# A change to a kernel

A Trainium2 kernel in Tile. Each change is traced through the code before it is run; then its result is given, and at the end why.

## The inputs

From the reference program:

~~~python
kernel_name = 'mk_gnn_resnorm_d2_gnn_r16_d9120f'
def setup_inputs(seed: int=0):
    np.random.seed(seed)
    _w = jnp.asarray
    def _rec_inputs():
        import jax
        import jax.numpy as jnp
        _gk = jax.random.key(seed)
        x = -0.0003713 + 1 * jax.random.normal(jax.random.fold_in(_gk, 1), (6250, 256), jnp.float32)
        src = jax.random.randint(jax.random.fold_in(_gk, 2), (100000,), 0, 6250, jnp.int32)
        dst = jnp.minimum((6250 * jax.random.uniform(jax.random.fold_in(_gk, 3), (100000,)) ** 2.0).astype(jnp.int32), 99999)
        _o = jnp.argsort(dst, stable=True)
        src = src[_o]
        dst = dst[_o]
        edge_type_8 = jax.random.randint(jax.random.fold_in(_gk, 12), (100000,), 0, 8, jnp.int32)
        return (x, src, dst, edge_type_8)
    x, src, dst, edge_type_8 = _rec_inputs()
    def _L0_gnn_setup():
        import jax, jax.numpy as jnp
        import numpy as np
        N, E, D, R, L = (3125, 15625, 256, 8, 3)
        key = jax.random.key(seed)
        k = jax.random.split(key, 7)
        scale = 1.0 / np.sqrt(D)
        x = jax.random.normal(k[0], (N, D), dtype=jnp.float32)
        edge_index = jax.random.randint(k[1], (2, E), 0, N, dtype=jnp.int64)
        edge_type = jax.random.randint(k[2], (E,), 0, R, dtype=jnp.int64)
        W_rel = jax.random.normal(k[3], (L, R, D, D), dtype=jnp.float32) * scale
        W_root = jax.random.normal(k[4], (L, D, D), dtype=jnp.float32) * scale
        bias = jax.random.normal(k[5], (L, D), dtype=jnp.float32) * 0.02
        return {'x': x, 'edge_index': edge_index, 'edge_type': edge_type, 'W_rel': W_rel, 'W_root': W_root, 'bias': bias}
    _L0_gnn_all = _L0_gnn_setup()
    _L0_gnn_in = {k: v for k, v in _L0_gnn_all.items() if k in ('W_rel', 'W_root', 'bias')}
    del _L0_gnn_all
    def _L1_gnn_setup():
        import jax, jax.numpy as jnp
        import numpy as np
        N, IN_CH, HEADS, OUT_CH, E = (3125, 256, 4, 64, 50000)
        key = jax.random.key(seed)
        k1, k2, k3, k4, k5 = jax.random.split(key, 5)
        x = jax.random.normal(k1, (N, IN_CH), dtype=jnp.float32)
        edge_index = jax.random.randint(k2, (2, E), 0, N, dtype=jnp.int64)
        bw = float(np.sqrt(6.0 / (IN_CH + HEADS * OUT_CH)))
        ba = float(np.sqrt(6.0 / (HEADS + OUT_CH)))
        weight = jax.random.uniform(k3, (IN_CH, HEADS * OUT_CH), jnp.float32, -bw, bw)
        attn_l = jax.random.uniform(k4, (HEADS, OUT_CH), jnp.float32, -ba, ba)
        attn_r = jax.random.uniform(k5, (HEADS, OUT_CH), jnp.float32, -ba, ba)
        return {'x': x, 'edge_index': edge_index, 'weight': weight, 'attn_l': attn_l, 'attn_r': attn_r}
    _L1_gnn_all = _L1_gnn_setup()
    _L1_gnn_in = {k: v for k, v in _L1_gnn_all.items() if k in ('weight', 'attn_l', 'attn_r')}
    del _L1_gnn_all
    return {'x': x, 'src': src, 'dst': dst, 'edge_type_8': edge_type_8, 'L0_gnn_W_rel': _L0_gnn_in['W_rel'], 'L0_gnn_W_root': _L0_gnn_in['W_root'], 'L0_gnn_bias': _L0_gnn_in['bias'], 'L1_gnn_weight': _L1_gnn_in['weight'], 'L1_gnn_attn_l': _L1_gnn_in['attn_l'], 'L1_gnn_attn_r': _L1_gnn_in['attn_r']}
~~~

## The kernel

This version passes the check below. Parts that the changes do not touch are left out, as marked.

~~~python
import math
from contextlib import ExitStack
import concourse.bass as bass
import concourse.tile as tile
from concourse import bass_isa, mybir
from concourse.bass import ds
from concourse.masks import make_identity
from concourse._compat import with_exitstack
F32 = mybir.dt.float32
I32 = mybir.dt.int32
BF16 = mybir.dt.bfloat16
AF = mybir.ActivationFunctionType
ALU = mybir.AluOpType
AX = mybir.AxisListType
PSUM = bass.MemoryType.PSUM
DRAM = bass.MemoryType.DRAM
DVE = mybir.EngineType.DVE
P = 128
EPS = 1e-5
GT = 4
# ... lines 21 to 35 stand in the diff
LEAD = 6
GWIN = 256
# ... lines 38 to 44 stand in the diff
        self.CH = (self.T + P - 1) // P
        self.W = []
        for c in range(self.CH * P // WB):
            f = min(1.0, (c + 1) * WB * P / E)
            step = 2.0 * N * f / E
# ... lines 50 to 61 stand in the diff
        return self.reach(range(self.TH, tm)) & self.reach(range(tm, self.T))
    def order(self):
        g = [list(range(k, min(k + GT, self.T))) for k in range(self.TH, self.T, GT)][::-1]
        a = [[t for t in k if t >= self.TM] for k in g if k[-1] >= self.TM]
        b = [[t for t in k if t < self.TM] for k in g if k[0] < self.TM]
        n = max(1, len(b) - LEAD)
        seq, k = [], 0
        for i, g in enumerate(b):
            while k < len(a) and k * n <= i * len(a):
                seq.append((0, a[k]))
                k += 1
            seq.append((1, g))
        return seq + [(0, g) for g in a[k:]]
    def hot_high(self, t):
        return self.N * ((P * (t + 1) + NEAR) / self.E) ** 2
    def hot_low(self, t):
        return self.N * (max(0, P * t - NEAR) / self.E) ** 2 - 1.0
    def hot_tiles(self, n):
        return [t for t in range(self.TH)
                if self.hot_low(t) - 0.01 <= n <= self.hot_high(t) + 0.01]
    def high(self, t):
        return max(self.N * ((P * (t + 1) + MARGIN) / self.E) ** 2, 127.0)
    def low(self, t):
        return self.N * (max(0.0, P * t - MARGIN) / self.E) ** 2 - 1.0
# ... lines 86 to 99 left out
    bias: bass.AP,
    weight: bass.AP,
    attn_l: bass.AP,
    attn_r: bass.AP,
    out: bass.AP,
):
    nc = tc.nc
    N, D = x.shape
    E = src.shape[0]
# ... lines 109 to 115 stand in the diff
    const = ctx.enter_context(tc.tile_pool(name="const", bufs=1))
    dram = ctx.enter_context(tc.tile_pool(name="dram", bufs=1, space=DRAM))
    xs = [x] + [dram.tile([N, D], F32, name=f"x{l}") for l in range(1, L)]
    xb = [None] + [dram.tile([N, 3 * D // 2], F32, name=f"xb{l}") for l in range(1, L)]
    flag = const.tile([1, 1], I32, name="flag")
    fast(tc, const, pl, x, xs, xb, src, dst, edge_type, w_rel, w_root, bias, weight,
         attn_l, attn_r, out, flag)
    bad = nc.values_load(flag[0:1, 0:1], min_val=0, max_val=6 * T + P)
    with tc.If(bad > 0):
        general(tc, x, src, dst, edge_type, w_rel, w_root, bias, weight, attn_l, attn_r, out)
def fast(tc, const, pl, x, xs, xb, src, dst, edge_type, w_rel, w_root, bias, weight,
         attn_l, attn_r, out, flag):
    nc = tc.nc
    N, D = x.shape
    E = src.shape[0]
    L, R = w_rel.shape[0], w_rel.shape[1]
    H, DH = attn_l.shape
    KC = D // P
    NT, T, CH, WMAX = pl.NT, pl.T, pl.CH, pl.WMAX
    KR = KC * R
    with ExitStack() as top:
        tab = top.enter_context(tc.tile_pool(name="tab", bufs=1))
        ident = tab.tile([P, P], F32, name="ident")
        idx = tab.tile([P, CH * P], I32, name="idx")
        key = tab.tile([P, CH * P], F32, name="key")
        pos = tab.tile([1, CH * P], I32, name="pos")
        iota_p = tab.tile([P, 1], F32, name="iota_p")
        eps = tab.tile([P, 1], F32, name="eps")
        bias_b = tab.tile([P, L, D], F32, name="bias_b")
        w1x = tab.tile([P, KC, D + 2 * H], F32, name="w1x")
        altab = tab.tile([P, NT, H], F32, name="altab")
        al3 = tab.tile([P, 3, NT, H], BF16, name="al3")
        ga = tab.tile([P, NT, H], F32, name="ga")
# ... lines 149 to 155 stand in the diff
        hl = tab.tile([P, pl.TH], F32, name="hl")
        dram = top.enter_context(tc.tile_pool(name="lanes", bufs=1, space=DRAM))
        lane = dram.tile([NT * P], I32, name="lane")
        with tc.tile_pool(name="ps_p", bufs=2, space=PSUM) as ps_p:
            tables(tc, pl, ps_p, src, dst, edge_type, ident, idx, key, pos, iota, iota_p,
                   lane, hk, hl, hif, dt, flag, R, H)
        y = dram.tile([NT * P, D], F32, name="y")
        with ExitStack() as s:
            wp = s.enter_context(tc.tile_pool(name="wp", bufs=1))
            sp = s.enter_context(tc.tile_pool(name="sp", bufs=1))
            xp = s.enter_context(tc.tile_pool(name="xp", bufs=3))
            ps_w = s.enter_context(tc.tile_pool(name="ps_w", bufs=4, space=PSUM))
            ps_d = s.enter_context(tc.tile_pool(name="ps_d", bufs=2, space=PSUM))
            ps_t = s.enter_context(tc.tile_pool(name="ps_t", bufs=1, space=PSUM))
            S = [sp.tile([P, KR, n * P + PAD], F32, name=f"S{f}") for f, n in enumerate(NS)]
            hold = {j: sp.tile([P, D], F32, name=f"hold{j}") for j in sorted(pl.shared(pl.TM))}
            nc.vector.memset(eps, EPS)
            for t in S:
                nc.scalar.memzero(t)
            nc.sync.dma_start(bias_b, bias.rearrange("l d -> (l d)").partition_broadcast(P))
            with tc.tile_pool(name="fold", bufs=2) as fp:
                fold_weights(tc, fp, w1x, weight, attn_l, attn_r)
            def load_w(l):
                q = nc.sync if l else nc.scalar
                wr = wp.tile([P, KC, R, D], F32, name="wr")
                wo = wp.tile([P, KC, D], F32, name="wo")
                for k in range(KC):
                    q.dma_start(
# ... lines 184 to 194 stand in the diff
                    with ExitStack() as u:
# ... lines 196 to 203 stand in the diff
        with tc.manual_schedule():
            attention(tc, pl, opn, A, al3, ga, hif, dt, yT0, iota, ident, eps, w1x, altab, y, out, H)
def tables(tc, pl, ps_t, src, dst, edge_type, ident, idx, key, pos, iota, iota_p, lane, hk, hl,
           hif, dt, flag, R, H):
    nc = tc.nc
    E, NT, T, CH, WMAX = pl.E, pl.NT, pl.T, pl.CH, pl.WMAX
    TF = E // P
    with tc.tile_pool(name="prep", bufs=1) as prep:
        make_identity(nc, ident)
        row = prep.tile([P, iota.shape[1]], F32, name="row")
        nc.gpsimd.iota(row, pattern=[[1, iota.shape[1]]], base=0, channel_multiplier=0,
                       allow_small_or_imprecise_dtypes=True)
        nc.gpsimd.iota(iota_p, pattern=[[0, 1]], base=0, channel_multiplier=1,
                       allow_small_or_imprecise_dtypes=True)
        tn = prep.tile([P, CH], F32, name="tn")
        nc.gpsimd.iota(tn, pattern=[[P, CH]], base=0, channel_multiplier=1,
                       allow_small_or_imprecise_dtypes=True)
        nc.scalar.copy(iota, row)
        raw, flt = [], []
        for i, (a, eng) in enumerate(((src, nc.sync), (dst, nc.scalar), (edge_type, nc.sync))):
# ... lines 224 to 229 left out
            if TF < T:
                eng.dma_start(r[n:n + 1, CH - 1], a[E - P:E].unsqueeze(0))
# ... lines 232 to 236 left out
            raw.append(r)
            flt.append(prep.tile([P, CH, P], F32, name=f"flt{i}"))
        sf, df, tf = flt
        parts = [(max(0, CH - 2), CH)]
        while parts[-1][0]:
            parts.append((max(0, parts[-1][0] - 4), parts[-1][0]))
        def turned(o, f, c0, c1):
            pt = ps_t.tile([P, 4 * P], F32, name="pt")
            for c in range(c0, c1):
                nc.tensor.transpose(pt[:, (c - c0) * P:(c - c0 + 1) * P], f[:, c], ident)
            nc.vector.tensor_copy(o[:, c0 * P:c1 * P], pt[:, :(c1 - c0) * P])
        for c0, c1 in parts:
            nc.vector.tensor_copy(sf[:, c0:c1], raw[0][:, c0:c1])
            turned(idx, sf, c0, c1)
        wm = prep.tile([P, CH], F32, name="wm")
        for b, w in enumerate(pl.W):
# ... lines 253 to 256 left out
        lim = float(pl.N) / float(E) ** 2
# ... lines 258 to 261 left out
        nc.vector.tensor_tensor(most, most, wm, ALU.subtract)
# ... lines 263 to 272 left out
        at = prep.tile([P, CH], F32, name="at")
# ... lines 274 to 279 left out
        def place(o, c0, c1):
            m0, m1 = pl.TM // P, (pl.TM + P - 1) // P
# ... lines 282 to 285 left out
            if m0 < m1 and c0 <= m0 < c1:
# ... lines 287 to 289 left out
                nc.vector.tensor_scalar(m, tn[:, m0:m1], float(pl.TM) - 0.5, None, op0=ALU.is_gt)
                nc.vector.tensor_tensor(up, up, o[:, m0:m1], ALU.subtract)
                nc.vector.scalar_tensor_tensor(o[:, m0:m1], up, m, o[:, m0:m1],
                                               op0=ALU.mult, op1=ALU.add)
        for c0, c1 in parts:
            nc.vector.tensor_copy(df[:, c0:c1], raw[1][:, c0:c1])
            nc.scalar.copy(tf[:, c0:c1], raw[2][:, c0:c1])
            nc.vector.tensor_reduce(lo[:, c0:c1], df[:, c0:c1], AX.X, ALU.min)
            nc.vector.tensor_tensor(
                sf[:, c0:c1], df[:, c0:c1],
                lo[:, c0:c1].unsqueeze(2).to_broadcast([P, c1 - c0, P]), ALU.subtract)
# ... lines 301 to 303 left out
            turned(key, sf, c0, c1)
# ... lines 305 to 308 left out
            for c in range(c0, c1):
                nc.tensor.matmul(pr[0:1, (c - c0) * P:(c - c0 + 1) * P], posf[:, c:c + 1], ident,
                                 start=True, stop=True)
            nc.vector.tensor_copy(pos[0:1, c0 * P:c1 * P], pr[0:1, :(c1 - c0) * P])
        ht = prep.tile([P, P], F32, name="ht")
        hi_i = prep.tile([P, pl.TH], I32, name="hi_i")
        nc.vector.scalar_tensor_tensor(ht, df[:, 0], 512.0, tf[:, 0], op0=ALU.mult, op1=ALU.add)
        ph = ps_t.tile([P, 4 * P], F32, name="pt")
        nc.tensor.transpose(ph[:, :P], ht, ident)
        nc.tensor.transpose(ph[:, P:2 * P], df[:, 0], ident)
        nc.vector.tensor_copy(dt, ph[:, P:P + NT])
        hn_i = prep.tile([P, NT], I32, name="hn_i")
        nc.vector.tensor_scalar(hn_i, idx[:, :NT], 7, None, op0=ALU.arith_shift_right)
        nc.vector.tensor_copy(hif, hn_i)
        nc.vector.tensor_scalar(hi_i, idx[:, :pl.TH], 7, None, op0=ALU.arith_shift_right)
        nc.vector.tensor_copy(hl, hi_i)
        nc.vector.scalar_tensor_tensor(hk, hl, float(R), ph[:, :pl.TH], op0=ALU.mult, op1=ALU.add)
        nc.vector.tensor_scalar(hi_i, idx[:, :pl.TH], P - 1, None, op0=ALU.bitwise_and)
        nc.vector.tensor_copy(hl, hi_i)
        if TF < T:
            nc.vector.memset(key[:P - (E - TF * P), T - 1:T], -1.0)
# ... lines 330 to 336 left out
        nc.vector.tensor_tensor(a, hi, lo, ALU.subtract)
# ... lines 338 to 356 left out
        nc.vector.tensor_scalar(b, tn, float(pl.TH) - 0.5, None, op0=ALU.is_lt)
# ... lines 358 to 368 left out
def fold_weights(tc, mp, w1x, weight, attn_l, attn_r):
    nc = tc.nc
    D = weight.shape[0]
    H, DH = attn_l.shape
    KC = D // P
    nc.sync.dma_start(w1x[:, :, :D], weight.rearrange("(k p) e -> p k e", p=P))
    for i, a in enumerate((attn_r, attn_l)):
        t = mp.tile([P, GT, D], F32, name="msg")
        ab, pr = t[:, 0], t[:, 1:1 + KC]
        nc.sync.dma_start(ab, a.rearrange("h d -> (h d)").partition_broadcast(P))
        nc.vector.tensor_tensor(pr, w1x[:, :, :D], ab.unsqueeze(1).to_broadcast([P, KC, D]),
                                ALU.mult)
# ... lines 381 to 387 stand in the diff
    KC = D // P
    R = wr.shape[2]
    NT = pl.NT
    LAST = N - (NT - 1) * P
    NG = len(groups)
    table = xs[l]
    done = ([], [])
    late = {j for f, j in ready if f == 0}
    def rows(j):
        return P if j < NT - 1 else LAST
    def onehot(i):
        g = groups[i][1]
        w = R * pl.W[g[0] // WB]
        oh = op.tile([P, GT, R * pl.WMAX], BF16 if l else F32, name="oh")
        nc.vector.tensor_tensor(
            oh[:, :len(g), :w], iota[:, :w].unsqueeze(1).to_broadcast([P, len(g), w]),
            key[:, g[0]:g[-1] + 1].unsqueeze(2).to_broadcast([P, len(g), w]), ALU.is_equal)
        return oh
    def places(i):
        f, g = groups[i]
        _, v = nc.values_load_multi_w_load_instructions(
            pos[0:1, g[0]:g[-1] + 1], engines=[DVE], min_val=0, max_val=NS[f] * P - 1,
            skip_runtime_bounds_check_because="a remainder of the ring's size")
        return v
    def gather(i):
        g = groups[i][1]
        msg = mp.tile([P, GT, 3 * D // 2 if l else D], F32, name="msg")
        for q, t in enumerate(g):
            nc.gpsimd.indirect_dma_start(
                out=msg[:, q, :], out_offset=None, in_=xb[l] if l else table,
                in_offset=bass.IndirectOffsetOnAxis(ap=idx[:, t:t + 1], axis=0))
        return msg
    def windows(i, msg, oh):
        g = groups[i][1]
        w = R * pl.W[g[0] // WB]
# ... lines 423 to 425 left out
        for n, (q, t) in enumerate(reversed(list(enumerate(g)))):
# ... lines 427 to 429 left out
            for k in range(KC):
                if l == 0:
                    nc.tensor.matmul(pw[:, k * w:(k + 1) * w], msg[:, q, k * P:(k + 1) * P],
                                     oh[:, q, :w], start=True, stop=True)
                    continue
# ... lines 435 to 439 left out
            res.append((q, t, pw))
        return res
    def add(i, wins, vals):
        f, g = groups[i]
        n = NS[f]
        W = pl.W[g[0] // WB]
        for q, t, pw in wins:
            a, b = pl.touched(t)
            o = S[f][:, :, ds(vals[q], W)]
            ins = nc.vector.tensor_tensor(
                o, o, pw.rearrange("p (a b) -> p a b", b=W), ALU.add)
            for j in done[f][-n:]:
                assert j > b
                if all((j - m) % n for m in range(a, b + 1)):
                    tc.declare_no_dep(ins.ins, group=f"used{l}_{f}_{j}",
                                      reason="the window lies in other node tiles of the ring")
            for h, j in ready:
                assert (h != f or j <= b or j in done[f]
                        or j % n not in [m % n for m in range(a, b + 1)])
    def load_rows(j):
        n = rows(j)
        t = xp.tile([P, D], F32, name="xin", bufs=3)
# ... lines 462 to 465 left out
    xres = {}
    def load_residual(j):
        n = rows(j)
        t = xres[j] = xp.tile([P, D], F32, name="xres", bufs=2)
# ... lines 470 to 472 left out
    def turn(t, xT=None):
        pt = ps_t.tile([P, 4 * P], F32, name="pt")
        for k in range(KC):
            nc.tensor.transpose(pt[:, k * P:(k + 1) * P], t[:, k * P:(k + 1) * P], ident)
        if xT is None:
            xT = xp.tile([P, KC, P], F32, name="xT", bufs=4)
        nc.scalar.copy(xT.rearrange("p k n -> p (k n)"), pt[:, :D])
        return xT
    def fold(f, j):
        n = NS[f]
        if j % n == 0 and j:
            nc.vector.tensor_tensor(S[f][:, :, :PAD], S[f][:, :, :PAD], S[f][:, :, n * P:],
                                    ALU.add)
            nc.vector.memset(S[f][:, :, n * P:], 0.0)
    def cols(f, j):
        at = (j % NS[f]) * P
        return S[f][:, :, at:at + P]
    def dense(f, j, xT):
        pd = ps_d.tile([P, 512], F32, name="pd")
        s = cols(f, j)
        for k in range(KC if xT is not None else 0):
            nc.tensor.matmul(pd[:, :D], xT[:, k], wo[:, k], start=(k == 0), stop=False)
            yield
        for k in range(KC):
            for r in range(R):
                i = nc.tensor.matmul(pd[:, :D], s[:, k * R + r], wr[:, k, r],
                                     start=(xT is None and k == r == 0), stop=(k == KC - 1 and r == R - 1))
                tc.add_to_no_dep_group(f"used{l}_{f}_{j}", i.ins)
                if k < KC - 1 or r < R - 1:
                    yield
        done[f].append(j)
        fin.append((f, j, pd))
# ... lines 505 to 510 stand in the diff
            nc.vector.tensor_copy(hold[j], pd[:, :D])
            return
        if j in hold:
            nc.vector.tensor_tensor(pd[:, :D], pd[:, :D], hold[j], ALU.add)
        nc.vector.tensor_tensor(pd[:, :D], pd[:, :D], bias_b[:, l], ALU.add)
        if not final:
            h = xp.tile([P, D], F32, name="h", bufs=2)
            nc.scalar.activation(h, pd[:, :D], AF.Relu)
# ... lines 519 to 531 stand in the diff
        st = xp.tile([P, 6], F32, name="st")
        mv = xp.tile([P, 2], F32, name="mv")
        rs = xp.tile([P, 1], F32, name="rs")
        nc.vector.bn_stats(st, z)
        nc.vector.bn_aggr(mv, st)
        nc.scalar.activation(rs, mv[:, 1:2], AF.Sqrt, bias=eps)
        nc.vector.reciprocal(rs, rs)
        yt = xp.tile([P, 3 * D // 2], F32, name="yt", bufs=2)[:, :D]
        nc.vector.tensor_scalar(yt, z, mv[:, 0:1], rs, op0=ALU.subtract, op1=ALU.mult)
        nc.sync.dma_start(y[j * P:(j + 1) * P, :], yt)
        return yt
    def logits(j, yt):
        if j == 0:
            turn(yt, yT0)
            return
        if prepared:
            opn.append(j)
        yT = turn(yt)
        pt = ps_t.tile([P, 4 * P], F32, name="pt")
        for k in range(KC):
            nc.tensor.matmul(pt[:, :H], yT[:, k], w1x[:, k, D + H:D + 2 * H],
                             start=(k == 0), stop=(k == KC - 1))
# ... lines 554 to 561 stand in the diff
                if t not in lows:
                    lows[t] = hp.tile([P, P], BF16, name="low", bufs=LOWS)
                    nc.vector.tensor_scalar(lows[t], iota[:, :P], hl[:, t:t + 1], None,
                                            op0=ALU.is_equal)
                    gone = list(lows)[:-LOWS]
                    assert not any(u in gone for _, u in pairs[m:] + [k[:2] for k in made])
                oh = hp.tile([P, NT * R], BF16, name="sel", bufs=SELS)
                nc.vector.tensor_scalar(oh, iota[:, :NT * R], float(512 * n), hk[:, t:t + 1],
                                        op0=ALU.add, op1=ALU.is_equal)
                made.append((n, t, oh))
            if m >= SELS - 2:
                n, t, oh = made.pop(0)
                tiles = pl.hot_tiles(n)
                if t == tiles[0]:
                    pc = ps_d.tile([P, 512], F32, name="pd")
                nc.tensor.matmul(pc[:, :NT * R], lows[t], oh, start=(t == tiles[0]),
                                 stop=(t == tiles[-1]))
                if t == tiles[-1]:
                    nc.scalar.copy(A[:, :, n * R:(n + 1) * R],
                                   pc[:, :NT * R].rearrange("p (j r) -> p j r", r=R))
                    nc.vector.tensor_reduce(top[:, n:n + 1], pc[:, :NT * R], AX.X, ALU.max)
            yield
        most = hp.tile([P, 2], F32, name="most")
        nc.vector.tensor_reduce(most[:, 0:1], top, AX.X, ALU.max)
        nc.vector.tensor_scalar(most[:, 0:1], most[:, 0:1], 256.5, None, op0=ALU.is_gt)
        nc.vector.memset(most[:, 1:2], 1.0)
        pt = ps_t.tile([P, 4 * P], F32, name="pt")
        nc.tensor.matmul(pt[0:1, 0:1], most[:, 0:1], most[:, 1:2], start=True, stop=True)
        nc.vector.tensor_copy(most[0:1, 0:1], flag)
        nc.vector.tensor_tensor(most[0:1, 0:1], most[0:1, 0:1], pt[0:1, 0:1], ALU.add)
        nc.vector.tensor_copy(flag, most[0:1, 0:1])
        yield
    def products():
        B = GT
        loads = [range(a, min(a + B, NT)) for a in range(0, NT, B)]
        def load(js):
            t = mp.tile([P, GT, 3 * D // 2 if l else D], F32, name="msg")[:, :, :D]
            full = len(js) if js[-1] < NT - 1 or LAST == P else len(js) - 1
            if full < len(js):
                nc.vector.memset(t[:, full], 0.0)
                nc.sync.dma_start(t[:LAST, full], table[(js[0] + full) * P:N, :])
            if full:
# ... lines 604 to 620 stand in the diff
                    nc.sync.dma_start(x3[:LAST, full], xb[l][(js[0] + full) * P:N, :])
                if full:
                    nc.sync.dma_start(x3[:, :full], xb[l][js[0] * P:(js[0] + full) * P, :].rearrange(
                        "(t p) d -> p t d", p=P))
                yield
# ... lines 626 to 640 stand in the diff
                                         stop=(j == js[-1] and c == 2))
            yield
            if m == 0:
                nc.vector.tensor_copy(sums, ph[:, :HH * D])
            else:
                nc.vector.tensor_tensor(sums, sums, ph[:, :HH * D], ALU.add)
        pt = ps_t.tile([P, 4 * P], F32, name="pt")
        for h in range(HH):
            for k in range(KC):
                nc.tensor.transpose(pt[:, (h * KC + k) * P:(h * KC + k + 1) * P],
                                    sums[:, h * D + k * P:h * D + (k + 1) * P], ident)
        for k in range(KC):
            for h in range(HH):
                o = cols(1, 0)[:, k * R:(k + 1) * R, h * HN:(h + 1) * HN]
                q = (h * KC + k) * P
                nc.vector.tensor_tensor(
                    o, o, pt[:, q:q + P].rearrange("p (n r) -> p r n", r=R), ALU.add)
        yield
    al3, ga, hif, yT0, lane, dst, iota_p = att
    prepared, opn = [], [0]
    def prepare():
        low, high = halves(A)
        prepared.append(True)
        split3(nc, xp, al3.rearrange("p c j h -> p c (j h)"), altab.rearrange("p j h -> p (j h)"))
# ... lines 665 to 667 left out
        for m in range(len(parts) + 2):
            todo = []
            if 0 <= m - 1 < len(parts):
                js = parts[m - 1]
                e = slice(js[0] * P, (js[-1] + 1) * P)
                t = ints.pop(m - 1)
                for k, o in enumerate((low, high)):
                    nc.vector.tensor_scalar(o[:, e], t[:, k * B * P:k * B * P + len(js) * P],
                                            iota_p, None, op0=ALU.is_equal)
            if m < len(parts):
                js = parts[m]
                t = hp.tile([P, GT, D], F32, name="ints")
                ints[m] = t.rearrange("p a d -> p (a d)").bitcast(I32)
                e = slice(js[0] * P, (js[-1] + 1) * P)
                for k, a in enumerate((lane, dst)):
                    nc.sync.dma_start(ints[m][:, k * B * P:k * B * P + len(js) * P],
                                      a[e].partition_broadcast(P))
            if m >= 2:
                js = parts[m - 2]
                t = hp.tile([P, GT, D], F32, name="picks").rearrange("p a d -> p (a d)")
                mask = t[:, :len(js) * NT].rearrange("p (a b) -> p a b", b=NT)
                nc.vector.tensor_tensor(
                    mask, iota[:, :NT].unsqueeze(1).to_broadcast([P, len(js), NT]),
                    hif[:, js[0]:js[-1] + 1].unsqueeze(2).to_broadcast([P, len(js), NT]),
                    ALU.is_equal)
                for j0 in range(js[0], js[-1] + 1, 2):
# ... lines 694 to 702 left out
                    todo.append((j0, n, pb))
            yield
# ... lines 705 to 712 left out
            yield
    last = {}
    for (f, j), i in ready.items():
        if f == 0 or j not in late:
            last[j] = (i, f)
    fetch = {}
    for j, (i, f) in last.items():
        fetch.setdefault(max(0, i - 5), []).append(j)
    early = {}
    for j, (i, f) in last.items():
        early.setdefault(max(0, i - 2), []).append(j)
# ... lines 724 to 730 stand in the diff
        nc.vector.memset(altab, 0.0)
    for i in range(NG + 5):
# ... lines 733 to 739 stand in the diff
        for j in sorted(fetch.get(i, []), reverse=True):
            held[j] = load_rows(j)
        if i < NG:
            msg = gather(i)
            vals = places(i)
        if i + AHEAD < NG:
            ohs.append(onehot(i + AHEAD))
# ... lines 747 to 752 stand in the diff
            if yt is not None:
                log.append((i, (j, yt)))
        fin.clear()
        if i < NG:
            wins = windows(i, msg, ohs.pop(0))
        n = PIECE * max(1, len(turned)) if i < NG else KC * (R + 1)
        while turned and n > 0:
            if next(turned[0], False) is False:
                turned.pop(0)
                break
# ... lines 763 to 768 stand in the diff
            xTs[j] = turn(held.pop(j))
        for f, j in sorted((k for k, r in ready.items() if r == i), key=lambda k: -k[1]):
            fold(f, j)
            kept = f == 1 and j in late
# ... lines 773 to 779 stand in the diff
    st = pool.tile([P, n, 6], F32, name=f"st_{tag}")
    mv = pool.tile([P, n, 2], F32, name=f"mv_{tag}")
    rs = pool.tile([P, n], F32, name=f"rs_{tag}")
    for t in range(n):
        nc.vector.bn_stats(st[:, t], z[:, t])
        nc.vector.bn_aggr(mv[:, t], st[:, t])
    nc.scalar.activation(rs, mv[:, :, 1], AF.Sqrt, bias=eps)
    nc.vector.reciprocal(rs, rs)
    for t in range(n):
        nc.vector.tensor_scalar(o[:, t], z[:, t], mv[:, t, 0:1], rs[:, t:t + 1],
                                op0=ALU.subtract, op1=ALU.mult)
def store(nc, out, o, j0, g):
    N = out.shape[0]
    NT = (N + P - 1) // P
    last = N - (NT - 1) * P
# ... lines 795 to 798 left out
    if full < g:
        nc.sync.dma_start(out[(j0 + full) * P:N, :], o[:last, full])
def softmax(nc, a, s, m, g, H):
    nc.vector.scalar_tensor_tensor(a, s, 0.01, s, op0=ALU.mult, op1=ALU.max)
    nc.vector.tensor_reduce(m, a, AX.X, ALU.max)
    nc.vector.tensor_tensor(a, a, m.unsqueeze(2).to_broadcast([P, g, H]), ALU.subtract)
# ... lines 805 to 808 left out
def halves(A):
    v = A.rearrange("p j s -> p (j s)")
    n = v.shape[1] // 2
    return v[:, :n], v[:, n:]
def split3(nc, pool, o, v):
    r = pool.tile(list(v.shape), F32, name="rest", bufs=1)
    nc.vector.tensor_copy(o[:, 0], v)
    nc.vector.tensor_tensor(r, v, o[:, 0], ALU.subtract)
    nc.vector.tensor_copy(o[:, 1], r)
    nc.vector.tensor_tensor(r, r, o[:, 1], ALU.subtract)
    nc.vector.tensor_copy(o[:, 2], r)
def attention(tc, pl, opn, A, al3, ga, hif, dt, yT0, iota, ident, eps, w1x, altab, y, out, H):
    nc = tc.nc
    NT = pl.NT
    D = y.shape[1]
    KC = D // P
    DH = D // H
    NL = len(opn)
    HD = H * DB
    assert HD == P
    G = min(7, 512 // ((NL + 1) * 3 * H))
    with ExitStack() as s:
        q1 = s.enter_context(tc.tile_pool(name="q1", bufs=1))
        q2 = s.enter_context(tc.tile_pool(name="q2", bufs=2))
# ... lines 833 to 836 left out
        low, high = halves(A)
        parts = [range(a, min(a + G, NT)) for a in range(0, NT, G)]
        parts = parts[1:-1] + parts[:1] + parts[-1:]
        def rows_of(js):
# ... lines 841 to 844 left out
        ygs = {c: rows_of(parts[c]) for c in range(3)}
        ohd = q1.tile([P, NT, DB], F32, name="ohd")
        nc.vector.tensor_tensor(ohd, iota[:, :DB].unsqueeze(1).to_broadcast([P, NT, DB]),
                                dt.unsqueeze(2).to_broadcast([P, NT, DB]), ALU.is_equal)
        mask = q1.tile([P, NT, NL], F32, name="mask")
        for n, j in enumerate(opn):
# ... lines 851 to 854 left out
        for k in range(KC):
            nc.scalar.copy(
# ... lines 857 to 863 left out
        assert opn[0] == 0
        for n, j in enumerate(opn[1:]):
# ... lines 866 to 877 left out
        nc.scalar.copy(xt, pz[:, :DH])
# ... lines 879 to 882 left out
        for js in parts:
            g, e = len(js), slice(js[0], js[-1] + 1)
            pg = ps_1.tile([P, 512], F32, name="p1")
            for u, t in enumerate(js):
# ... lines 887 to 907 left out
        for c, js in enumerate(parts):
# ... lines 909 to 912 left out
        def weighted(js):
            g = len(js)
            bt = q2.tile([P, G, P], F32, name="bt")
            for u0 in range(0, g, 4):
                n = min(4, g - u0)
                pb = ps_2.tile([P, 512], F32, name="p2")
                for u in range(n):
                    nc.tensor.transpose(pb[:, u * P:(u + 1) * P],
                                        bn[:, js[0] + u0 + u].rearrange("p h d -> p (h d)"), ident)
                nc.scalar.copy(bt[:, u0:u0 + n].rearrange("p n q -> p (n q)"), pb[:, :n * P])
# ... lines 923 to 963 left out
        pos = {0: weighted(parts[0])}
        prev = None
        for c in range(n + 1):
            if c + 1 < n:
                pos[c + 1] = weighted(parts[c + 1])
            if c < n:
                z = summed(parts[c], pos.pop(c), ygs.pop(c))
                if c + 3 < n:
                    ygs[c + 3] = rows_of(parts[c + 3])
# ... lines 973 to 980 left out
def general(tc, x, src, dst, edge_type, w_rel, w_root, bias, weight, attn_l, attn_r, out):
    nc = tc.nc
    N, D = x.shape
    E = src.shape[0]
    L, R = w_rel.shape[0], w_rel.shape[1]
    H, DH = attn_l.shape
    KC = D // P
    NT = (N + P - 1) // P
    NP = NT * P
    EB = P * GK
    NB = (E + EB - 1) // EB
    NFB = E // EB
    TP = (E - NFB * EB) // GK
    assert TP * GK == E - NFB * EB
    LAST = N - (NT - 1) * P
    AW = NP + GWIN
    TW = D + H
    CW = GCW
    with ExitStack() as ctx:
        const = ctx.enter_context(tc.tile_pool(name="gconst", bufs=1))
        dram = ctx.enter_context(tc.tile_pool(name="gdram", bufs=1, space=DRAM))
        ident = const.tile([P, P], F32, name="gident")
        make_identity(nc, ident)
        iota = const.tile([P, GWIN], F32, name="giota")
        nc.gpsimd.iota(iota, pattern=[[1, GWIN]], base=0, channel_multiplier=0,
# ... lines 1006 to 1008 left out
        bias_sb = const.tile([P, L, KC], F32, name="gbias")
        with nc.allow_non_contiguous_dma("768 biases"):
            nc.scalar.dma_start(bias_sb, bias.rearrange("l (k p) -> p l k", p=P))
        xr = dram.tile([N * R, D], F32, name="xr")
        tab = dram.tile([N, TW], F32, name="gtab")
        tab_l = dram.tile([N, H], F32, name="gtab_l")
# ... lines 1015 to 1017 left out
        def load_x(t, c0, nt):
            full = nt if c0 + nt < NT or LAST == P else nt - 1
            if full < nt:
                nc.vector.memset(t[:, full, :], 0.0)
                nc.sync.dma_start(t[:LAST, full, :], x[(c0 + full) * P:N, :])
# ... lines 1023 to 1026 left out
        with ExitStack() as s:
            idxp = s.enter_context(tc.tile_pool(name="gidxp", bufs=1))
            wp = s.enter_context(tc.tile_pool(name="gw", bufs=1))
            p2 = s.enter_context(tc.tile_pool(name="gp2", bufs=2))
            ps_t = s.enter_context(tc.tile_pool(name="gps_t", bufs=2, space=PSUM))
            ps_m = s.enter_context(tc.tile_pool(name="gps_m", bufs=3, space=PSUM))
            ps_w = s.enter_context(tc.tile_pool(name="gps_w", bufs=2, space=PSUM))
            idx = idxp.tile([P, NB, GK], I32, name="gidx_t")
# ... lines 1035 to 1044 left out
            with tc.tile_pool(name="gprep", bufs=1) as prep:
                ty = prep.tile([P, NB, GK], I32, name="gty")
                dsti = prep.tile([P, NB, GK], I32, name="gdsti")
                load_edges(idx, src, 0)
                load_edges(ty, edge_type, 0)
                load_edges(dsti, dst, -1)
                nc.vector.tensor_scalar(idx, idx, float(R), None, op0=ALU.mult)
                nc.vector.tensor_tensor(idx, idx, ty, ALU.add)
# ... lines 1053 to 1066 left out
                nc.vector.tensor_tensor(
                    rel, rel, mx[:, 0].unsqueeze(2).to_broadcast([P, NB, GK]), ALU.subtract)
                nc.vector.tensor_copy(lo_i, mx[:, 0])
                nc.vector.tensor_tensor(mm[:, 0], mx[:, 1], mx[:, 0], ALU.subtract)
# ... lines 1071 to 1074 left out
            def dense(l, wr, wo):
                for c in range((NP + CW - 1) // CW):
# ... lines 1077 to 1080 left out
                    if l == 0:
                        xin = p2.tile([P, CW // P, D], F32, name="gxin")
                        load_x(xin, n0 // P, nt)
                        for t in range(nt):
                            pt = ps_t.tile([P, KC, P], F32, name="gpt")
                            for k in range(KC):
                                nc.tensor.transpose(pt[:, k], xin[:, t, k * P:(k + 1) * P], ident)
                            nc.vector.tensor_copy(xT[:, :, t * P:(t + 1) * P], pt)
                    else:
                        for k in range(KC):
                            nc.scalar.activation(xT[:, k, :cw], agg[:, k, n0:n0 + cw], AF.Relu,
                                                 bias=bias_sb[:, l - 1, k:k + 1])
                    for o in range(KC):
                        pr = ps_m.tile([P, CW], F32, name="gpm")
                        for k in range(KC):
                            nc.tensor.matmul(pr[:, :cw], wo[:, k, o * P:(o + 1) * P],
                                             xT[:, k, :cw], start=(k == 0), stop=(k == KC - 1))
                        nc.vector.tensor_copy(agg[:, o, n0:n0 + cw], pr[:, :cw])
                    for t in range(nt):
                        j = n0 // P + t
                        rows = P if j < NT - 1 else LAST
                        st = p2.tile([P, R, D], F32, name="gst")
                        for q in range(R // 2):
                            pm = ps_m.tile([P, CW], F32, name="gpm")
                            for k in range(KC):
                                nc.tensor.matmul(pm, xT[:, k, t * P:(t + 1) * P],
                                                 wr[:, k, 2 * q:2 * q + 2, :],
# ... lines 1108 to 1110 left out
                        nc.sync.dma_start(
                            xr[j * P * R:(j * P + rows) * R, :].rearrange("(n r) d -> n r d", r=R),
                            st[:rows])
            def edges():
                with tc.For_i(0, NB) as b:
# ... lines 1116 to 1120 left out
                    nc.vector.tensor_copy(ib, idx[:, ds(b, 1), :].rearrange("p b k -> p (b k)"))
# ... lines 1122 to 1127 left out
                    with tc.For_i(0, more + 1) as i:
                        at = nc.s_assert_within(lo + i * GWIN, 0, NP - 1)
                        oh = p2.tile([P, GK, GWIN], F32, name="goh")
                        nc.vector.tensor_tensor(
                            oh, iota.unsqueeze(1).to_broadcast([P, GK, GWIN]),
# ... lines 1133 to 1141 left out
            for l in range(L):
                wr = wp.tile([P, KC, R, D], F32, name="gwr")
                wo = wp.tile([P, KC, D], F32, name="gwo")
                for k in range(KC):
                    nc.sync.dma_start(
                        wr[:, k], w_rel[l, :, k * P:(k + 1) * P, :].rearrange("r p e -> p r e"))
                    nc.sync.dma_start(wo[:, k], w_root[l, k * P:(k + 1) * P, :])
                dense(l, wr, wo)
                edges()
        hold = ctx.enter_context(tc.tile_pool(name="ghold", bufs=1))
        q1 = ctx.enter_context(tc.tile_pool(name="gq1", bufs=1))
        q2 = ctx.enter_context(tc.tile_pool(name="gq2", bufs=2))
        ps_a = ctx.enter_context(tc.tile_pool(name="gps_a", bufs=2, space=PSUM))
        w_sb = hold.tile([P, KC, D], F32, name="gw_sb")
        nc.sync.dma_start(w_sb, weight.rearrange("(k p) e -> p k e", p=P))
        attn = hold.tile([P, 2, D], F32, name="gattn")
        for i, a in enumerate((attn_l, attn_r)):
            nc.sync.dma_start(attn[:, i], a.rearrange("h d -> (h d)").partition_broadcast(P))
        y = hold.tile([P, NT, D], F32, name="gy")
        gidx = hold.tile([P, 2, NT], I32, name="ggidx")
        for i, a in enumerate((src, dst)):
# ... lines 1163 to 1167 left out
            nc.sync.dma_start(ei[NT - 1:NT, :LAST], a[(NT - 1) * P:N].unsqueeze(0))
            nc.vector.tensor_copy(ef, ei)
            pe = ps_a.tile([P, NT], F32, name="gpe")
            nc.tensor.transpose(pe, ef, ident[:NT, :NT])
            nc.vector.tensor_copy(gidx[:, i], pe)
        for j in range(NT):
            rows = P if j < NT - 1 else LAST
# ... lines 1175 to 1177 left out
            for k in range(KC):
                nc.scalar.activation(hT[:, k], agg[:, k, j * P:(j + 1) * P], AF.Relu,
                                     bias=bias_sb[:, L - 1, k:k + 1])
            z = q2.tile([P, 1, D], F32, name="gz")
            ph = ps_a.tile([P, KC, P], F32, name="gph")
            for k in range(KC):
                nc.tensor.transpose(ph[:, k], hT[:, k], ident)
            nc.vector.tensor_tensor(z[:, 0], xin[:, 0], ph.rearrange("p k d -> p (k d)"), ALU.add)
            layernorm(nc, q2, y[:, j:j + 1], z, 1, eps, "ga")
            py = ps_a.tile([P, KC, P], F32, name="gph")
            for k in range(KC):
                nc.tensor.transpose(py[:, k], y[:, j, k * P:(k + 1) * P], ident)
# ... lines 1190 to 1205 left out
        for j in range(NT):
# ... lines 1207 to 1219 left out
            pd = q2.tile([P, 1, H, DH], F32, name="gpd")
# ... lines 1221 to 1233 left out
def kernel(**inputs):
# ... lines 1235 to 1239 left out
    for name in _INS:
        a = _np.ascontiguousarray(inputs[name])
        arrays[f"in_{name}_dram"] = a
        args.append(nc.dram_tensor(f"in_{name}_dram", a.shape, mybir.dt.from_np(a.dtype),
                                   kind="ExternalInput").ap())
    shape = inputs["x"].shape
    args.append(nc.dram_tensor("out_0_dram", shape, F32, kind="ExternalOutput").ap())
# ... lines 1247 to 1250 left out
~~~

## The check

Each version is built for the chip and then run in the instruction-level simulator with its race detector on. The run must end, and the outputs must be finite and agree with the reference within bounds. A version can fail by a data race, a semaphore race, a deadlock, NaN or inf, wrong values, a read of memory that it has not written, or a refusal by the build. The simulator fills memory that was never written with NaN and refuses most reads of bytes that still belong to an earlier tile. Tile gives a tile its slot at its first write; tiles of one tag take their slots in the order in which the code first writes them, while other ready work may be reordered; a deadlock over slots is found when the kernel is built. The race detector takes semaphore waits and drains, with what follows from them, as order. Queue order serves between TensorE's matmuls and transposes, except in the row-tile case below; on another engine it does not order a compute instruction's write after an earlier compute instruction's read, whatever the distance. It also counts as data races, when nothing orders them, two engines on one PSUM bank and 32-partition quadrant, reads included; two matmuls from different row tiles of one tiling mode into one bank and quadrant; and two Pool instructions in which different Q7 cores both read or both write the same 16 partitions, the cores being counted from each operand's start partition. A wait on an engine's compute instruction covers its earlier compute instructions. Most reads of SBUF or PSUM bytes last written under another tensor's name are refused, padding included.

## Change 1, to the kernel above

~~~diff
--- before.py
+++ after.py
@@ -21,15 +21,15 @@
 NS = (4, 3)
 PAD = 32
 MARGIN = 800
-HOT = 32
+HOT = 16, 32
 SELS = 6
 LOWS = 15
-COUNT_AT = 8
-HOT_AT = 148, 130
+COUNT_AT = 46, 8
+HOT_AT = 130, 130
 NEAR = 450
 DB = 32
 PREP_AT = 164
-BUFS = 8, 8, 6
+BUFS = 8, 7, 6
 PIECE = 6
 WB = 32
 AHEAD = 4
@@ -38,7 +38,7 @@
 GK = 8
 GCW = 512
 class Plan:
-    def __init__(self, N, E, R):
+    def __init__(self, N, E, R, hot, TM=None):
         self.N, self.E = N, E
         self.NT = (N + P - 1) // P
         self.T = (E + P - 1) // P
@@ -50,12 +50,14 @@
             self.W.append(min(PAD, math.ceil(P * step + 5 * math.sqrt(P) * step + 2)))
         self.WMAX = max(self.W)
         self.TH = 0
-        while self.hot_high(self.TH) < HOT - 0.01:
+        while self.hot_high(self.TH) < hot - 0.01:
             self.TH += 1
         self.TH -= self.TH % GT
         mid = (self.T + self.TH) // 2
         self.TM = min(range(mid - 16, mid + 16),
                       key=lambda t: (len(self.shared(t)), abs(t - mid)))
+        if TM is not None:
+            self.TM = TM
     def reach(self, tiles):
         return {j for t in tiles for j in range(self.touched(t)[0], self.touched(t)[1] + 1)}
     def shared(self, tm):
@@ -109,7 +111,7 @@
     L, R = w_rel.shape[0], w_rel.shape[1]
     H, DH = attn_l.shape
     KC = D // P
-    pl = Plan(N, E, R)
+    pl = Plan(N, E, R, HOT[1])
     NT, T, CH, WMAX = pl.NT, pl.T, pl.CH, pl.WMAX
     LAST = N - (NT - 1) * P
     assert R * WMAX * KC <= 512 and E >= NT * P and NT <= P
@@ -149,7 +151,7 @@
         hif = tab.tile([P, NT], F32, name="hif")
         dt = tab.tile([P, NT], F32, name="dt")
         yT0 = tab.tile([P, KC, P], F32, name="yT0")
-        A = tab.tile([P, NT, HOT * R], BF16, name="A")
+        A = tab.tile([P, NT, HOT[1] * R], BF16, name="A")
         psi = top.enter_context(tc.tile_pool(name="psi", bufs=1, space=PSUM))
         iota = psi.tile([P, max(R * WMAX, NT * R)], F32, name="iota")
         hk = tab.tile([P, pl.TH], F32, name="hk")
@@ -184,11 +186,15 @@
                         wr[:, k], w_rel[l, :, k * P:(k + 1) * P, :].rearrange("r p e -> p r e"))
                     q.dma_start(wo[:, k], w_root[l, k * P:(k + 1) * P, :])
                 return wr, wo
-            groups = pl.order()
-            ready = {}
-            for i, (f, g) in enumerate(groups):
-                for j in pl.reach(g):
-                    ready[f, j] = i
+            first = Plan(N, E, R, HOT[0], pl.TM)
+            work = {}
+            for p in (first, pl):
+                groups = p.order()
+                ready = {}
+                for i, (f, g) in enumerate(groups):
+                    for j in p.reach(g):
+                        ready[f, j] = i
+                work[p] = groups, ready
             with tc.manual_schedule():
                 for l in range(L):
                     wr, wo = load_w(l)
@@ -196,8 +202,9 @@
                         op = u.enter_context(tc.tile_pool(name=f"op{l}", bufs=AHEAD + 2))
                         hp = u.enter_context(tc.tile_pool(name=f"hp{l}", bufs=1))
                         mp = u.enter_context(tc.tile_pool(name=f"mp{l}", bufs=BUFS[min(l, len(BUFS) - 1)]))
+                        p = pl if l else first
                         opn = layer(
-                            tc, pl, l, l == L - 1, groups, ready, S, hold, A, hk, hl, idx, key,
+                            tc, p, first, l, l == L - 1, *work[p], S, hold, A, hk, hl, idx, key,
                             pos, iota, ident, wr, wo, bias_b, x, xs, xb, eps, w1x, altab, y,
                             (al3, ga, hif, yT0, lane, dst, iota_p), flag,
                             mp, op, xp, hp, ps_w, ps_d, ps_t, H)
@@ -381,7 +388,7 @@
         for k in range(KC):
             nc.vector.tensor_reduce(w1x[:, k, D + i * H:D + (i + 1) * H],
                                     pr[:, k].rearrange("p (h d) -> p h d", h=H), AX.X, ALU.add)
-def layer(tc, pl, l, final, groups, ready, S, hold, A, hk, hl, idx, key, pos, iota, ident, wr, wo,
+def layer(tc, pl, first, l, final, groups, ready, S, hold, A, hk, hl, idx, key, pos, iota, ident, wr, wo,
           bias_b, x, xs, xb, eps, w1x, altab, y, att, flag, mp, op, xp, hp, ps_w, ps_d, ps_t, H):
     nc = tc.nc
     N, D = x.shape
@@ -505,6 +512,14 @@
     def clear(f, j):
         i = nc.scalar.memzero(cols(f, j))
         tc.add_to_no_dep_group(f"used{l}_{f}_{j}", i.ins)
+    splits = []
+    def split(j, pd, t, o):
+        r = xp.tile([P, D], F32, name="xres", bufs=2)
+        nc.vector.scalar_tensor_tensor(r, pd[:, :D], 0.0, o[:, 0], op0=ALU.max, op1=ALU.subtract)
+        nc.scalar.copy(o[:, 1], r)
+        yield
+        nc.vector.tensor_tensor(o[:, 2], r, o[:, 1], ALU.subtract)
+        nc.sync.dma_start(xb[l + 1][j * P:j * P + rows(j), :], t[:rows(j)])
     def finish(f, j, pd):
         n = rows(j)
         if f == 1 and j in late:
@@ -519,13 +534,8 @@
             nc.sync.dma_start(xs[l + 1][j * P:j * P + n, :], h[:n])
             t = xp.tile([P, 3 * D // 2], F32, name="yt", bufs=2)
             o = t.bitcast(BF16).rearrange("p (c d) -> p c d", c=3)
-            r = xp.tile([P, D], F32, name="rest", bufs=1)
-            nc.vector.tensor_scalar(o[:, 0], pd[:, :D], 0.0, None, op0=ALU.max)
-            nc.vector.scalar_tensor_tensor(r, pd[:, :D], 0.0, o[:, 0], op0=ALU.max,
-                                           op1=ALU.subtract)
-            nc.vector.tensor_copy(o[:, 1], r)
-            nc.vector.tensor_tensor(o[:, 2], r, o[:, 1], ALU.subtract)
-            nc.sync.dma_start(xb[l + 1][j * P:j * P + n, :], t[:n])
+            nc.scalar.activation(o[:, 0], pd[:, :D], AF.Relu)
+            splits.append(split(j, pd, t, o))
             return
         z = xp.tile([P, D], F32, name="h", bufs=2)
         nc.vector.scalar_tensor_tensor(z, pd[:, :D], 0.0, xres.pop(j), op0=ALU.max, op1=ALU.add)
@@ -554,8 +564,13 @@
         nc.vector.tensor_copy(altab[:, j], pt[:, :H])
     def count():
         lows, made, pc = {}, [], None
-        top = hp.tile([P, HOT], F32, name="top")
-        pairs = [(n, t) for n in range(HOT) for t in pl.hot_tiles(n)]
+        nodes = range(HOT[0])
+        if l:
+            nodes = [n for n in range(HOT[1])
+                     if n >= HOT[0] or pl.hot_tiles(n) != first.hot_tiles(n)]
+        top = hp.tile([P, HOT[1]], F32, name="top")
+        nc.vector.memset(top, 0.0)
+        pairs = [(n, t) for n in nodes for t in pl.hot_tiles(n)]
         for m in range(len(pairs) + SELS - 2):
             if m < len(pairs):
                 n, t = pairs[m]
@@ -604,17 +619,17 @@
                 nc.sync.dma_start(t[:, :full], table[js[0] * P:(js[0] + full) * P, :].rearrange(
                     "(t p) d -> p t d", p=P))
             return t
-        HH = HOT * R // P
-        HN = HOT // HH
+        HH = HOT[min(l, 1)] * R // P
+        HN = P // R
         sums = hp.tile([P, HH * D], F32, name="sums")
-        x3 = hp.tile([P, GT, 3 * D // 2], F32, name="x3")
+        x3 = hp.tile([P, GT, 3 * D // 2], F32, name="x3") if l else None
         rows_of, ph, m = {} if l else {0: load(loads[0])}, None, 0
         yield
         for m, js in enumerate(loads):
             g = len(js)
-            part = x3.rearrange("p a d -> p (a d)").bitcast(BF16).rearrange(
-                "p (a c d) -> p c a d", c=3, d=D)
             if l:
+                part = x3.rearrange("p a d -> p (a d)").bitcast(BF16).rearrange(
+                    "p (a c d) -> p c a d", c=3, d=D)
                 full = g if js[-1] < NT - 1 or LAST == P else g - 1
                 if full < g:
                     nc.vector.memset(x3[:, full], 0.0)
@@ -626,15 +641,17 @@
             else:
                 if m + 1 < len(loads):
                     rows_of[m + 1] = load(loads[m + 1])
-                t = rows_of.pop(m)[:, :g]
-                nc.scalar.copy(part[:, 0, :g], t)
-                nc.vector.tensor_tensor(t, t, part[:, 0, :g], ALU.subtract)
-                nc.scalar.copy(part[:, 1, :g], t)
+                t = rows_of.pop(m)
+                a = hp.tile([P, GT, P], F32, name="counts")
+                nc.scalar.copy(a[:, :g], A[:, js[0]:js[-1] + 1, :P])
                 yield
-                nc.vector.tensor_tensor(part[:, 2, :g], t, part[:, 1, :g], ALU.subtract)
             ph = ps_d.tile([P, 512], F32, name="pd")
             for h in range(HH):
                 for n, j in enumerate(js):
+                    if l == 0:
+                        nc.tensor.matmul(ph[:, :D], a[:, n], t[:, n], start=(n == 0),
+                                         stop=(j == js[-1]))
+                        continue
                     for c in range(3):
                         nc.tensor.matmul(ph[:, h * D:(h + 1) * D], A[:, j, h * P:(h + 1) * P],
                                          part[:, c, n], start=(n == c == 0),
@@ -724,7 +741,7 @@
     held, turned, xTs = {}, [], {}
     ohs = [onehot(i) for i in range(min(AHEAD, NG))]
     fin, log = [], []
-    counting = count() if l == 0 else iter(())
+    counting = count() if l < 2 else iter(())
     hot = products()
     prep = prepare() if final else iter(())
     if final:
@@ -733,7 +750,7 @@
         ahead = i >= PREP_AT and (i >= NG or groups[i][0] == 1)
         if ahead:
             next(prep, None)
-        for _ in range(2 if i >= COUNT_AT else 0):
+        for _ in range(2 if i >= COUNT_AT[min(l, 1)] else 0):
             next(counting, None)
         if i >= HOT_AT[min(l, 1)]:
             next(hot, None)
@@ -747,6 +764,8 @@
         for j, yt in [t for k, t in log if k <= i - 2]:
             logits(j, yt)
         log = [(k, t) for k, t in log if k > i - 2]
+        if fin:
+            splits[:] = [p for p in splits if next(p, False) is None]
         for f, j, pd in fin:
             yt = finish(f, j, pd)
             clear(f, j)
@@ -763,6 +782,8 @@
             n -= 1
         if i < NG:
             add(i, wins, vals)
+        for _ in range(1 if i < NG else 2):
+            splits[:] = [p for p in splits if next(p, False) is None]
         if ahead:
             next(prep, None)
         for j in sorted(early.get(i, []), reverse=True):
@@ -773,7 +794,7 @@
             if final and not kept:
                 load_residual(j)
             turned.append(dense(f, j, None if kept else xTs.pop(j)))
-    assert not (turned or fin or log or held or xTs)
+    assert not (splits or turned or fin or log or held or xTs)
     assert next(counting, None) is None and next(hot, 0) == 0 and next(prep, None) is None
     return sorted(opn)
 def layernorm(nc, pool, o, z, n, eps, tag):
~~~

### Trace

1. The hunks, in order.
- Constants: `HOT = 16, 32`, `COUNT_AT = 46, 8`, `HOT_AT = 130, 130`, `BUFS = 8, 7, 6` (mp1 loses one slot).
- `Plan` takes `hot` and an optional `TM`. `pl` uses 32. `A` stays `[P, 49, 256]` bf16.
- `first` is a plan with hot 16 and the same `TM`. Layer 0 uses it, with its own `groups` and `ready`.
- New generator `split`: tag `xres`, reads `pd`, writes `o[:, 1]`, `o[:, 2]`, stores to `xb[l + 1]`.
- `finish`: `o[:, 0]` moves to ScalarE, tag `rest` leaves, the rest is deferred.
- `count`: nodes 0..15 in layer 0, a filtered list in layer 1, `top` zeroed.
- `products`: `HH` is 1 or 2, `HN = 16`. Layer 0 uses an fp32 tile `counts` and one matmul per node tile.
- Loop: `counting` runs for `l < 2`, `splits` advances at two places, the final assert covers it.

2. Plan sizes. T = 782, NT = 49. `hot_high(t) < 31.99` needs 128(t+1)+450 < 7154, so t ≤ 51 and TH = 52. For 15.99 the bound is 5058.06; t = 35 gives 5058 and passes, t = 36 fails, so TH = 36. Layer 0 has 746 window tiles, about 187 groups; later layers have 730, about 183. `hk` and `hl` have 52 columns, and layer 0 reads `t < 36`, inside them. `shared(TM)` is set by tiles near the middle, so `hold` has the same keys.

3. Does layer 0 count every edge once? Tiles 0..35 hold edges 0..4607, with dst near 6250·(4608/1e5)² = 13.3. `hot_high(35)` = 15.99, so nodes 0..15 cover them. Tiles 36..51 now go through windows. Their key, `pos` and `W` come from `tables(tc, pl, ...)` for all tiles; beside `hk` and `hl`, `b = tn < pl.TH - 0.5` treats hot tiles apart. The lines that use `b` are left out. `W` for tiles 32..63 is ceil(1.31+0.58+2) = 4, and a tile there spans about one node, so a window of 4 holds it. The body of `touched` is left out. Tile 36 lies below `TM`, so it belongs to ring 1, starting at node tile 0.

4. Does layer 1 find a consistent `A`? It recounts every node ≥ 16 and each node below 16 whose tile list differs between 36 and 52 tiles. `hot_low(36)` = 10.8 − 1 = 9.8, so nodes 10..15 differ and nodes 0..9 are kept. Columns 80..255 are rewritten by `nc.scalar.copy(A[:, :, n * R:(n + 1) * R], ...)`; columns 0..79 stay from layer 0, under the same name `A`. All 256 are written, and `prepare` overwrites `A` only in the final layer. `top` is memset, so skipped columns read 0.

5. Does counting end before `products` reads `A`? Layer 0: node n covers t from about (1265√n − 578)/128 to (1265√(n+1) + 450)/128, cut at 35. Node 0 has 14 tiles, node 1 12, nodes 2..9 about 10 to 12, nodes 10..15 fall from 9 to 2. The sum is near 145, plus 5 yields. From i = 46 to 130 at two per trip there are 170 calls, enough. Layer 1: nodes 10..20 have about 10 tiles, falling to 1 at node 31, near 165 pairs, against 2·123 = 246 calls. Both finish in code order first. The `lows` assert holds because a node spans at most 14 tiles against `LOWS = 15`.

6. `products` in layer 0. `HH = 1`; 13 loads, the last of one tile. `a[:, :g]` is `[128, g, 128]` fp32 from bf16 `A[..., :128]`, exact for counts ≤ 256. `matmul(ph[:, :D], a[:, n], t[:, n])` has both operands fp32 in SBUF, and 256 columns fit one bank; `start` at n = 0, `stop` at the last. The tail tile is memset before its 106 rows load. `counts` has one slot, and its readers are written before the next copy. The final add takes `cols(1, 0)[..., 0:16]` from `pt[:, k*128:...]` as `n r` with 16 nodes. It needs about 28 calls from i = 130, ending near 158, while ring 1's `dense` of node tile 0 starts only at the last group. For l ≥ 1, `HN = 16` equals the old 32 // 2.

7. Does `split` read `pd` before the bank is reused? `ps_d` has two slots for tag `pd`, shared by `dense`, `count` and `products`. `finish` runs at trip i, and stage one of `split` is written after `add` in the same trip. Between them `dense` may start one new `pd`: the loop breaks after a pop, so a finishing generator is not followed by another start in that trip. Worst case: the old `pd` X and a new `pd` Y, whose slot belongs to a `pc` or `ph`. If a `pc` is open across the trip, Y waits for X. Previously X was released in `finish`; now it is released by the DVE `scalar_tensor_tensor` after `add`. `add` waits on `windows` matmuls, written before Y on TensorE, so those complete. `add` also writes `S[f]`; its order against `dense` reads is write-after-read on matmuls written earlier. With Y's matmuls written before `add` and a dynamic slice `ds(vals[q], W)`, `add` depends on them unless exempted, and the exemption covers only `j in done[f]`.

8. Following that cycle: Y waits for X's slot, X's release waits for stage one, stage one sits behind `add` on DVE, and `add` waits for Y's reads of `S[f]`. It needs three conditions in one trip: a `finish` with split, an open `pc` or `ph`, and Y reading the same ring as `add`. With X freed late and the other slot held by a `pc` opened earlier and closed in a later trip, Y has no slot. A node has about 10 pairs at two per trip, so `pc` is open on most trips from 46 to 120 in layer 0 and from 8 to 92 in layer 1. About 50 tiles finish over 187 trips, and a `dense` of 18 pieces at 6 per trip takes three to four trips, so a finish followed at once by a new start is plausible. The first two matmuls read `xT` and `wo`; the next four read `S[f]`. The first write of Y already blocks TensorE. `order()` alternates rings, so `add` on Y's ring in that trip is frequent. Whether `turned` is non-empty at a finish depends on `ready`, whose `touched` is left out; two rings each giving a tile about every eight trips will collide at times. The passing code had X released before Y, so it gave no such edge.

9. Other places. `xres` has two slots; `r` lives from stage one to the next advance, and `load_residual` runs only in the final layer, where no split exists. `yt` has two slots, and `if fin:` finishes the earlier split first. `clear` touches `S`, not `pd`. The Relu activations on ScalarE and the DVE accesses to `pd` lie in one tile; Tile orders them. The three bf16 parts still sum to relu. After the loop's tail, two advances per trip empty `splits`. SBUF shrinks: `x3`, one `msg` slot and `rest` leave, 2 KiB of `counts` arrives.

10. Weighing. The data paths close. The one open fault is step 8: with an open `pc`, a delayed X and a new Y, the slot wait forms a cycle through `add` under `tc.manual_schedule()`. It depends on one coincidence among many trips, and it would be found at build. The forecast is a deadlock.

Verdict before the run: it deadlocks (chance of passing: 40 in 100).

### Result

The version deadlocked.

~~~text
DeadlockException: Deadlock detected!
Tile pd_3400 (needed by I-3401, InstMatmult from kernel.py::501) is waiting for a slot of tag 'pd' (without tag= or offset=, a tile's tag is its name) of pool 'ps_d' (bufs=2); all of that tag's slots are held by pd_3276, pd_3352.
Tile msg_3884 (needed by I-3887, InstDMACopy from kernel.py::423) is waiting for a slot of tag 'msg' (without tag= or offset=, a tile's tag is its name) of pool 'mp0' (bufs=8); all of that tag's slots are held by msg_3425, msg_3483, msg_3543, msg_3604, msg_3660, msg_3718, msg_3779, msg_3831.
If the tiles on a line above must be live at the same time, raise bufs= for their tag or give some of them another tag.
  line 1268, in kernel: with tile.TileContext(nc) as tc:
~~~

## Trying a fix

Step 8 found this fault. Layer 0's `pd_3400` fits its Y, with X and an open `pc` likely in `pd_3276` and `pd_3352`; `msg_3884` merely queues behind. Stage one of `split` must precede `dense` and `add`, while staying deferred past `finish` and `windows`.

~~~diff
--- before.py
+++ after.py
@@ -775,4 +775,6 @@
         if i < NG:
             wins = windows(i, msg, ohs.pop(0))
+        for _ in range(1 if i < NG else 2):
+            splits[:] = [p for p in splits if next(p, False) is None]
         n = PIECE * max(1, len(turned)) if i < NG else KC * (R + 1)
         while turned and n > 0:
@@ -783,6 +785,4 @@
         if i < NG:
             add(i, wins, vals)
-        for _ in range(1 if i < NG else 2):
-            splits[:] = [p for p in splits if next(p, False) is None]
         if ahead:
             next(prep, None)
~~~

X's last read now stands before Y's first matmul and before `add`, so Y's slot no longer waits on work behind Y. One advance per trip, two in the tail, still empties `splits`; `xres` and `yt` keep at most two users. VectorE may wait for the Relu before `add`, but that Relu needs nothing from Y. What remains is a value or race fault that the failed build hid, in the layer 0 products or the recount. A pass is likely. Chance of passing: 80 in 100.

The patched version passed the check.

The run confirms that taking X's last read before Y's first matmul and before `add` removes the deadlock, and that no value or race fault hid behind it; it does not name the holders' roles. The patched version was not run on a chip. The patch cures the fault. It gives up having `add` ahead of stage one on VectorE. Another place is `finish` itself, with less deferral.

## Why change 1 failed

The rule comes from the message: a tile gets no `pd` slot while both (bufs=2) are held. A tile's slot must therefore come free without work that stands behind the tile waiting for it.

What protected these lines before the change: the passing kernel had the same two slots and the same open `pc`, but it read `pd` for the last time inside `finish`, before the new `dense` and before `add`.

On a chip. The build stops while the instructions are being ordered, so no program exists and nothing reaches a chip.

The trace in hindsight. Steps 7 and 8 decided it with the right cycle; the runs bear it out, since moving only the place of the advance made the version pass.

False counts, harmless to the outcome:
- Step 5: "nodes 2..9 about 10 to 12" is 9 to 11; "near 145" is 138.
- Step 8: "from 46 to 120" is trips 48 to 116, and "from 8 to 92" is 10 to 92, since `pc` first opens at `m` = 4. "three to four trips" is three at 6 pieces per trip, and two once a second `dense` is queued (12 per trip). The rings do not each give a tile about every eight trips: `TM` is near 417, so ring 1 covers about 15 node tiles and ring 0 about 35, one in about twelve trips and one in about five.

Steps 3 and 8 rested on the left-out `touched`; steps 8 and 10 assumed that `tc.manual_schedule()` keeps code order. Step 3 was wrong on one source: `W` is set in `Plan.__init__` from N and E, not in `tables`. Step 9 was wrong that SBUF simply shrinks: `x3` leaves layer 0 only, `rest` stays in `xp` through `split3`, and layer 1 gains the `low`, `sel`, `top` and `most` tiles of `count`, about 8.5 KiB per partition against the 6 KiB of its lost `msg` slot. Neither bears on the outcome. The trace named no second fault, and the patched version showed none.

To carry over. When a change defers the last read of a tile, list every tile of its tag open at the next first write. If they fill the tag's slots, check whether the deferred read now waits, directly or through an instruction ahead of it, for the new tile's work.
